# A change to a kernel

A Trainium2 kernel in raw Bass. Each change is traced through the code before it is run; then its result is given, and at the end why.

## The inputs

From the reference program:

~~~python
kernel_name = 'mk_flamingo_gated_d1_seqx_r4_4a05f3'
~~~

The reference program's inputs, by name, type and shape:

~~~text
x: float32 [16, 100, 256]
ctx_1024: float32 [16, 361, 256]
g_xattn: float32 [1]
g_ffn: float32 [1]
L0_xattn_Wq: float32 [256, 256]
L0_xattn_bq: float32 [256]
L0_xattn_Wk: float32 [256, 256]
L0_xattn_bk: float32 [256]
L0_xattn_Wv: float32 [256, 256]
L0_xattn_bv: float32 [256]
L0_xattn_Wh: float32 [256, 256]
L0_xattn_bh: float32 [256]
L0_ffn_norm_w: float32 [256]
L0_ffn_w1: float32 [1024, 256]
L0_ffn_w3: float32 [1024, 256]
L0_ffn_w2: float32 [256, 1024]
L0_ffn_gate_w: float32 [8, 256]
L0_ffn_a1: float32 [8, 16, 256]
L0_ffn_b1: float32 [8, 1024, 16]
L0_ffn_a3: float32 [8, 16, 256]
L0_ffn_b3: float32 [8, 1024, 16]
L0_ffn_a2: float32 [8, 16, 1024]
L0_ffn_b2: float32 [8, 256, 16]
~~~

## The kernel

This version passes the check below. Parts that the changes do not touch are left out, as marked.

~~~python
from contextlib import ExitStack
import concourse.bass as bass
from concourse import mybir
ALU = mybir.AluOpType
ACT = mybir.ActivationFunctionType
F32 = mybir.dt.float32
F32R = mybir.dt.float32r
U32 = mybir.dt.uint32
I32 = mybir.dt.int32
AX = mybir.AxisListType
B, S, D = 16, 100, 256
T, TP = 361, 362
H, DH = 16, 16
KT = D // 128
# ... lines 15 to 20 left out
CS = 4 * S
NC = B // 4
E_, R, F = 8, 16, 1024
FT = F // 128
ER = E_ * R
LN_EPS, RMS_EPS = 1e-5, 1e-6
def spread(ap, axis, n):
    return ap.broadcast_to([n if i == axis else w for i, w in enumerate(ap.shape)])
def program(nc, x, ctxT, g_x, g_f, wqT, bq, wkT, bk, wvT, bv, whT, bh,
            norm_w, w1T, w3T, w2T, agT, b1T, b3T, a2T, b2T, out):
    es = ExitStack()
    with es:
        sb = lambda n, s, d=F32: es.enter_context(nc.sbuf_tensor(n, s, d))
        sem = lambda n: es.enter_context(nc.semaphore(n))
        o_dram = nc.dram_tensor("o_dram", [B, H * S, DH], F32, kind="Internal").ap()
        v_dram = nc.dram_tensor("v_dram", [H * S, DH], F32, kind="Internal").ap()
        q_dram = nc.dram_tensor("q_dram", [2, 128, NC, 4 * KT * S], F32, kind="Internal").ap()
# ... lines 38 to 66 left out
        with ExitStack() as early:
            sb0 = lambda n, s, d=F32: early.enter_context(nc.sbuf_tensor(n, s, d))
# ... lines 69 to 71 left out
            qn = sb0("qn", [128, 2, 2, 4, KT, S], F32R)
# ... lines 73 to 112 left out
        tth, ttl, uth, utl, mk, wbT = [[None] * 2 for _ in range(6)]
        tth[0] = sb("tth0", [128, KT, CS], F32R)
        ttl[0] = sb("ttl0", [128, KT, CS], F32R)
        uTh = sb("uTh", [ER, 2, CS], F32R)
        uTl = sb("uTl", [ER, 2, CS], F32R)
        wbT[0] = sb("wbT0", [128, 2, CS])
        sil = sb("sil", [128, 2, CS])
        uth[0] = sb("uth0", [ER, 4, CS], F32R)
        utl[0] = sb("utl0", [ER, 4, CS], F32R)
        mk[0] = sb("mk0", [ER, 2, CS])
        md = sb("md", [ER, CS])
# ... lines 124 to 133 left out
        fo = sb("fo", [128, 2, CS])
        zm = sb("zm", [ER, CS])
        mk[1] = sb("mk1", [ER, 2, CS])
        wbT[1] = sb("wbT1", [128, 2, CS])
        uth[1] = sb("uth1", [ER, 4, CS], F32R)
        utl[1] = sb("utl1", [ER, 4, CS], F32R)
        ps = [es.enter_context(nc.psum_tensor(f"bank{i}", [128, 512], F32)) for i in range(8)]
        pS, pT, pO, pP = ps[0:2], ps[2:5], ps[5], ps[6:8]
        pY, pU, pZ = ps[0:2], ps[2:4], ps[4:6]
        later = NC - 1
        bG = [ps[6]] + [ps[6]] * later
        bU = [(ps[1], ps[0])] + [(ps[7], ps[6])] * later
        bI = [(ps[6], ps[1])] + [(ps[6], ps[7])] * later
# ... lines 147 to 152 stand in the diff
        lo_half, hi_half = slice(0, F // 2), slice(F // 2, F)
        lo_f, hi_f = slice(0, FT // 2), slice(FT // 2, FT)
# ... lines 155 to 158 left out
                       (a2[:, fs], a2h[:, fs], a2l[:, fs]), (w2[:, fs], w2h[:, fs], w2l[:, fs])]
        names = ("wq_in wk_in wv_in w_in sm_in cr_a cr_b exp_ok xo xi zero craw_ok ident_ok st0 st1 st2 st3 rstd_ok nmr_ok xb_ok xn_ok xn1_ok xnT_t xnT_ok ones va_ok "
# ... lines 161 to 167 stand in the diff
        kst = [[sem(f"s_kst{i}_{g}") for g in range(4)] for i in range(3)]
        klst = [[sem(f"s_klst{i}_{g}") for g in range(4)] for i in range(3)]
# ... lines 170 to 174 left out
        x_in = [sem(f"s_x_in{i}") for i in range(NC)]
        ctx_in = [sem(f"s_ctx_in{i}") for i in range(2)]
        q_out = [sem(f"s_q_out{i}") for i in range(2)]
# ... lines 178 to 181 left out
        def wait(eng, name, value):
            s = m[name] if isinstance(name, str) else name
            if isinstance(value, int) and value <= 0:
                return
            eng.wait_ge(s, value)
# ... lines 187 to 194 left out
        def _(sp):
# ... lines 196 to 212 left out
            def body(i):
                if i == -2:
                    for hl in range(2):
                        sp.wait_ge(m[("q_h", "q_l")[hl]], KT)
                        sp.dma_start(q_dram[hl, :, 0, 0:KT * S], qn[:, 0, hl, 0].rearrange("p j s -> p (j s)").bitcast(F32)).then_inc(q_first, 16)
                    sp.wait_ge(m["act_kh"], KT)
                    k_stack(0, 0)
                    sp.wait_ge(m["zero"], 3)
                    sp.wait_ge(q_first, 32)
                    src = q_dram[0].rearrange("(g o p) c s -> o p g c s", g=4, o=2)
                    for row in (0, 64):
                        for odd in range(2):
                            sp.dma_start(QS[0][row + DH * odd:row + DH * odd + DH, :, odd, :, :].rearrange("p g j s -> p g (j s)").bitcast(F32),
                                         src[odd][:, :, 0, 0:KT * S]).then_inc(qs0, 16)
                    for g in range(1, 4):
                        k_stack(0, g)
                    sp.wait_ge(m["q_l"], 2 * KT)
# ... lines 230 to 238 stand in the diff
                    for g in range(2, 4):
                        k_stack(1, g)
                    sp.dma_start(v_dram.rearrange("(h s) d -> h s d", h=H), spread(bv.rearrange("(h o d) -> h o d", h=H, o=1), 1, S)).then_inc(m["w_in"], 16)
                    sp.dma_start(wh[:], whT).then_inc(m["w_in"], 16)
                if has_k(i) and i >= 0:
                    wait(sp, "pe_st", i * UN)
                    sp.wait_ge(m["pe_s"], i * H + H)
                    sp.wait_ge(m["act_kh"], KT * (i + 3))
# ... lines 247 to 250 left out
                if has_o(i):
                    wait(sp, "dve_on", i)
                    sp.dma_start(o_dram[i - 1].rearrange("(h s) d -> s h d", h=H), on[:]).then_inc(m["xo"], 16)
# ... lines 254 to 272 left out
        def _(pool):
# ... lines 274 to 280 left out
            def low_w(w):
                pool.wait_ge(m["wkv_h"], w + 1)
                nc.gpsimd.tensor_tensor(wkv[:, w, 1], wst[:, w], wkv[:, w, 0].bitcast(F32), ALU.subtract).then_inc(m["wkv_l"], 1)
            def ctx_low(b):
                if b == 1:
                    pool.wait_ge(m["ctx_ha"], 1)
                else:
                    pool.wait_ge(m["ctx_h"], b if b else 1)
                nc.gpsimd.tensor_tensor(cth[:, b % 2, 1], craw[:, b % 2], cth[:, b % 2, 0].bitcast(F32), ALU.subtract).then_inc(m["ctx_l"], 1)
            def q_load(b, row, hl):
                src = q_dram[hl].rearrange("(g o p) c s -> o p g c s", g=4, o=2)[:, :, :, b // 4, b % 4 * KT * S:(b % 4 + 1) * KT * S]
                for odd in range(2):
                    pool.dma_start(QS[b % 3][row + DH * odd:row + DH * odd + DH, :, odd, :, :].rearrange("p g j s -> p g (j s)").bitcast(F32),
                                   src[odd]).then_inc(qst[b % 3], 16)
# ... lines 295 to 303 stand in the diff
                    (b1s[:, lo_half], b1T[:, lo_half]), (b3s[:, lo_half], b3T[:, lo_half]), (a2[:, lo_f], a2T[:, lo_f]), (ag[:], agT), (b2s[:], b2T))
            def late_load(n):
                if n == 0:
                    pool.wait_ge(q_out[0], 64)
                    pool.wait_ge(q_out[1], 64)
                dst, src = late[n]
                pool.dma_start(dst, src).then_inc(m["fw_in"], 16)
# ... lines 311 to 323 stand in the diff
                if i >= -1 and i + 4 < B:
                    ctx_load(i + 4)
                if i == -1:
                    k_stack_low(1)
                if i >= -1 and has_k(i):
                    wait(pool, "pe_st", i * UN)
                    wait(pool, q_out[((i + 2) // 4) % 2], 32 * ((i + 2) // 8 + 1))
# ... lines 331 to 346 left out
                if i == -1:
                    pool.dma_start(bhs[:], spread(bh.rearrange("(o d) -> o d", o=1), 0, S)).then_inc(m["sm_in"], 16)
                    pool.dma_start(gx[:], spread(g_x.rearrange("(o d) -> o d", o=1), 0, 128)).then_inc(m["sm_in"], 16)
                    pool.dma_start(gf[:], spread(g_f.rearrange("(o d) -> o d", o=1), 0, 128)).then_inc(m["sm_in"], 16)
                    pool.dma_start(nw[:], norm_w).then_inc(m["sm_in"], 16)
            def w_low(p):
                whole_w, high, low = pieces[p]
                pool.wait_ge(m["a_w"], p + 1)
# ... lines 355 to 363 stand in the diff
                    pool.wait_ge(m["a_uh"], 2 * n + 2)
                nc.gpsimd.tensor_tensor((uth, utl)[low][n % 2][:, 2:4], (uTh, uTl)[low][:].bitcast(F32),
                                        spread(md[:].rearrange("p (o s) -> p o s", o=1), 1, 2), ALU.mult).then_inc(m["p_u1"], 1)
            def slot_low(g, slot):
                pool.wait_ge(m["a_awh"], 2 * g + slot + 1)
                nc.gpsimd.tensor_tensor(awl[:, g % 2, slot], hb[:, slot], awh[:, g % 2, slot].bitcast(F32), ALU.subtract).then_inc(m["p_awl"], 1)
            def sum_low(g):
                pool.wait_ge(m["a_sh"], g + 1)
                nc.gpsimd.tensor_tensor(awsl[:, g % 2], aws[:], awsh[:, g % 2].bitcast(F32), ALU.subtract).then_inc(m["p_sl"], 1)
            for i in STEPS:
# ... lines 374 to 377 left out
                    w_low(2)
# ... lines 379 to 387 stand in the diff
                c, f = g // FT, g % FT
                if c + 1 < NC and f == 6:
                    second_u(c + 1, 0)
                slot_low(g, 0)
                if g < LAST:
                    slot_low(g, 1)
                    sum_low(g)
                if c + 1 < NC:
# ... lines 396 to 400 left out
        def _(act):
# ... lines 402 to 410 left out
            def ctx_high():
                act.wait_ge(ctx_in[1], 16)
                act.wait_ge(m["craw_ok"], 1)
                nc.scalar.activation(cth[:, 1, 0], craw[:, 1], ACT.Copy).then_inc(m["ctx_ha"], 1)
# ... lines 415 to 423 left out
            def q_high(c, j):
                act.wait_ge(m["q_mm"], c * KT + j + 1)
                wait(act, q_out[c % 2], 32 * (c // 2))
                if c == 2:
                    act.wait_ge(q_first, 32)
                nc.scalar.activation(qn[:, c % 2, 0, :, j, :], pT[j][:, 0:CS].rearrange("p (b s) -> p b s", b=4), ACT.Identity, bias=bqs[:, j:j + 1]).then_inc(m["q_h"], 1)
            def q_store(c):
                act.wait_ge(m["q_l"], c * KT + 2 * KT)
                for hl in range(2):
                    act.dma_start(q_dram[hl, :, c, :], qn[:, c % 2, hl].rearrange("p b j s -> p (b j s)").bitcast(F32)).then_inc(q_out[c % 2], 16)
            def k_high(b, j):
# ... lines 435 to 437 left out
                        wait(act, kst[(b - 2) % 3][g], stacked(32, b - 2, (b - 2) % 3))
# ... lines 439 to 445 stand in the diff
                                     ACT.Copy).then_inc(m["act_v"], 1)
# ... lines 447 to 449 left out
            def row_copy(b, half):
                act.wait_ge(m["pe_cT"], 2 * b + half + 1)
                wait(act, ("cr_a", "cr_b")[half], 16 * b)
                nc.scalar.activation(crow[:, half, :], row_bank(b, half)[0:H // 2, 0:S], ACT.Copy).then_inc(m["act_c"], 1)
            def row_send(b, half):
                act.wait_ge(m["act_c"], 2 * b + half + 1)
                act.dma_start(QS[b % 3][96:97, 2 * half:2 * half + 2, :, :, :].rearrange("o a b c d -> o (a b c d)").bitcast(F32),
                              crow[:, half, :].bitcast(F32)).then_inc(m[("cr_a", "cr_b")[half]], 16)
            def expo(b, u):
                n = b * UN + u
                t = u % NT
                act.wait_ge(m["pe_st"], n + 1)
# ... lines 462 to 472 stand in the diff
                act.wait_ge(m["st3"], n + 1)
# ... lines 474 to 487 left out
            k_high(0, 1)
# ... lines 489 to 518 stand in the diff
                    act.wait_ge(m["fw_in"], 8 * 16)
                    act.wait_ge(m["pe_v"], NT * B)
                    act.wait_ge(m["pe_st"], (B - 2) * UN)
                if p == 7:
                    act.wait_ge(m["fw2_in"], 6 * 16)
                nc.scalar.activation(high, whole_w, ACT.Copy).then_inc(m["a_w"], 1)
            def normed_x(n, k):
                b = 4 * n + k
                act.wait_ge(m["nw"], 13 if n < 2 else 26)
                wait(act, "pe_t1", 2 * n)
                nc.scalar.activation(tx[:, k], xs[:, b, :], ACT.Identity, bias=nms[:, b:b + 1], scale=scl[:, b:b + 1]).then_inc(m["a_tx"], 1)
            def tokens_high(n, j):
# ... lines 531 to 533 left out
                bank = pX[n][j]
# ... lines 535 to 539 left out
            def u_high(n, a):
                act.wait_ge(m["pe_u"], 2 * n + a + 1)
                nc.scalar.activation(uTh[:, a], bU[n][a][:, 0:CS], ACT.Copy).then_inc(m["a_uh"], 1)
            def silu(g, slot):
                n = 2 * g + slot
                act.wait_ge(m["pe_h1"], n + 1)
                wait(act, "d_hb", n - 1)
                nc.scalar.activation(sil[:, slot], pU[0][:, 0:CS], ACT.Silu).then_inc(m["a_sil"], 1)
            def slot_high(g, slot):
                act.wait_ge(m["d_aw"], 2 * g + slot + 1)
                wait(act, "pe_z", g - 1)
                nc.scalar.activation(awh[:, g % 2, slot], hb[:, slot], ACT.Copy).then_inc(m["a_awh"], 1)
            def sum_high(g):
                act.wait_ge(m["d_aws"], g + 1)
                wait(act, "pe_fy", g - 1)
                nc.scalar.activation(awsh[:, g % 2], aws[:], ACT.Copy).then_inc(m["a_sh"], 1)
# ... lines 556 to 561 stand in the diff
                    wait(act, "pe_pv", i * UN)
                    wait(act, "pe_oT", i - 1)
                    nc.scalar.activation(osb[:].rearrange("p q s -> p (q s)"), pO[:, 0:CS], ACT.Copy).then_inc(m["act_o"], 1)
                row_out(i, 1)
                expo(i, 0)
                if has_k(i):
                    k_high(b, 0)
                expo(i, 1)
# ... lines 570 to 610 left out
                if i == B - 2:
                    w_high(2)
                    w_high(3)
            def last_step(i):
                row_out(i, 1)
                expo(i, 0)
                act.wait_ge(m["pe_pv"], i * UN)
                act.wait_ge(m["pe_oT"], i - 1)
# ... lines 619 to 643 stand in the diff
            last_step(B - 1)
# ... lines 645 to 654 stand in the diff
                if more and f < 2 and c:
                    normed_x(c + 1, 2 * f)
                    normed_x(c + 1, 2 * f + 1)
# ... lines 658 to 661 left out
                if g:
# ... lines 663 to 668 stand in the diff
                    sum_high(g)
# ... lines 670 to 672 left out
                if more and f == 4:
# ... lines 674 to 679 stand in the diff
            nc.vector.memset(craw[:, :, :, T:TP], 0.0).then_inc(m["craw_ok"], 1)
            nc.vector.memset(KS[0][96:97].bitcast(F32), 1.0).then_inc(m["ones"], 1)
            def ctx_high(b):
                if b == 0:
                    dve.wait_ge(ctx_in[0], 16)
                else:
                    dve.wait_ge(ctx_sw[b % 2], 16 * (b // 2))
                    dve.wait_ge(m["pe_v"], NT * (b - 1))
                nc.vector.tensor_copy(cth[:, b % 2, 0], craw[:, b % 2]).then_inc(m["ctx_h"], 1)
# ... lines 689 to 694 left out
            def spread_of(n, b0, b1):
                dve.wait_ge(m["st0"], b1)
                for b in range(b0, b1):
                    nc.vector.bn_aggr(mv[:, b, :], stats[:, b, :]).then_inc(m["st1"], 1)
                dve.wait_ge(m["st1"], b1)
                nc.vector.tensor_scalar(rv[:, b0:b1], mv[:, b0:b1, 1], LN_EPS, None, ALU.add).then_inc(m["st2"], 1)
                dve.wait_ge(m["st2"], n + 1)
                nc.vector.reciprocal(rv[:, b0:b1], rv[:, b0:b1]).then_inc(m["st3"], 1)
            def shift_of(n, b0, b1):
                dve.wait_ge(m["rstd_ok"], n + 1)
                nc.vector.scalar_tensor_tensor(nmr[:, b0:b1], mv[:, b0:b1, 0], -1.0, rstd[:, b0:b1], ALU.mult, ALU.mult).then_inc(m["nmr_ok"], 1)
                dve.wait_ge(m["nmr_ok"], n + 1)
            def normed(b0, b1):
                for b in range(b0, b1):
                    nc.vector.tensor_scalar(xn[:, b % 8, :], xs[:, b, :], rstd[:, b:b + 1], nmr[:, b:b + 1],
                                            ALU.mult, ALU.add).then_inc(m["xn_ok"], 1)
            def q_low(c, j, r=slice(0, 4)):
                dve.wait_ge(m["q_h"], c * KT + j + 1)
                nc.vector.scalar_tensor_tensor(qn[:, c % 2, 1, r, j, :], pT[j][:, r.start * S:r.stop * S].rearrange("p (b s) -> p b s", b=r.stop - r.start),
                                               bqs[:, j:j + 1], qn[:, c % 2, 0, r, j, :].bitcast(F32),
                                               ALU.add, ALU.subtract).then_inc(m["q_l"], 1)
            def k_low(b, j):
                dve.wait_ge(m["act_kh"], KT * b + j + 1)
                if j == 0 and b > 1:
                    for g in range(4):
                        wait(dve, klst[(b - 2) % 3][g], stacked(16, b - 2, (b - 2) % 3))
                nc.vector.scalar_tensor_tensor(kn[:, b % 2, 1, j, :], pP[(1, 0)[j]][:, 0:TP], bks[:, j:j + 1],
                                               kn[:, b % 2, 0, j, :].bitcast(F32), ALU.add, ALU.subtract).then_inc(m["dve_kl"], 1)
            def variance(b):
                dve.wait_ge(m["dve_x1"], b + 1)
                nc.vector.bn_stats(stats[:, b, :], xs[:, b, :]).then_inc(m["g0"], 1)
                dve.wait_ge(m["g0"], b + 1)
                nc.vector.bn_aggr(mv[:, b, :], stats[:, b, :]).then_inc(m["g1"], 1)
# ... lines 728 to 748 left out
            def tokens_low(n, j):
                dve.wait_ge(m["a_tth"], 2 * n + j + 1)
                bank = pX[n][j]
# ... lines 752 to 768 left out
            def w_low(p):
                whole_w, high, low = pieces[p]
                dve.wait_ge(m["a_w"], p + 1)
                nc.vector.tensor_tensor(low, whole_w, high.bitcast(F32), ALU.subtract).then_inc(m["d_w"], 1)
            def weights_of_two(n):
                dve.wait_ge(m["pe_w"], n + 1)
                for slot, half in ((0, 0.5), (1, -0.5)):
                    nc.vector.tensor_scalar(wbT[n % 2][:, slot], bW[n][:, 0:CS], half, 0.5, ALU.mult, ALU.add).then_inc(m["d_wb"], 1)
            def u_low(n, a):
                dve.wait_ge(m["a_uh"], 2 * n + a + 1)
                nc.vector.tensor_tensor(uTl[:, a], bU[n][a][:, 0:CS], uTh[:, a].bitcast(F32), ALU.subtract).then_inc(m["d_ul"], 1)
            def masks(n):
                dve.wait_ge(m["pe_ix"], n + 1)
                for slot in range(2):
                    nc.vector.tensor_scalar(mk[n % 2][:, slot], bI[n][slot][:, 0:CS], erow[:, 0:1], 2.0,
                                            ALU.is_equal, ALU.mult).then_inc(m["d_mk"], 1)
            def first_u(n, low):
                dve.wait_ge(m["d_mk"], 2 * n + 2)
# ... lines 787 to 792 stand in the diff
                dve.wait_ge(m["pe_h3"], n + 1)
                wait(dve, "a_awh", n - 1)
                wait(dve, "p_awl", n - 1)
                nc.vector.tensor_tensor(hb[:, slot], sil[:, slot], pU[1][:, 0:CS], ALU.mult).then_inc(m["d_hb"], 1)
            def weighted(g, slot):
                n = 2 * g + slot
                dve.wait_ge(m["d_hb"], n + 1)
                if g % FT == 0 and slot == 0:
                    dve.wait_ge(m["d_wb"], 2 * (g // FT) + 2)
                nc.vector.tensor_tensor(hb[:, slot], hb[:, slot], wbT[g // FT % 2][:, slot], ALU.mult).then_inc(m["d_aw"], 1)
            def summed(g):
                dve.wait_ge(m["d_aw"], 2 * g + 2)
                wait(dve, "a_sh", g)
                wait(dve, "p_sl", g)
                nc.vector.tensor_tensor(aws[:], hb[:, 0], hb[:, 1], ALU.add).then_inc(m["d_aws"], 1)
            def slot_low_last():
                dve.wait_ge(m["a_awh"], 2 * LAST + 2)
                dve.wait_ge(m["pe_z"], LAST - 1)
                nc.vector.tensor_tensor(awl[:, LAST % 2, 1], hb[:, 1], awh[:, LAST % 2, 1].bitcast(F32), ALU.subtract).then_inc(m["d_al"], 1)
            def low_rank_last(slot):
                dve.wait_ge(m["pe_z"], LAST + slot + 1)
                dve.wait_ge(m["pe_out"], 2 * (NC - 1))
                nc.vector.tensor_tensor(zt[:, slot], pZ[slot][:, 0:CS], mk[(NC - 1) % 2][:, slot], ALU.mult).then_inc(m["d_zt"], 1)
            def low_rank(c):
                dve.wait_ge(m["pe_z"], FT * (c + 1))
                wait(dve, "pe_out", 2 * c)
                for slot in range(2):
                    nc.vector.tensor_tensor(zt[:, slot], pZ[slot][:, 0:CS], mk[c % 2][:, slot], ALU.mult).then_inc(m["d_zt"], 1)
                dve.wait_ge(m["d_zt"], 2 * c + 2)
                wait(dve, "pe_b2", 2 * c)
# ... lines 823 to 829 stand in the diff
                nc.vector.scalar_tensor_tensor(xb, ps[6 + pair][0:S, 0:2 * D], tgf[0:S, :], xb, ALU.mult, ALU.add).then_inc(m["f_out"], 1)
            def shares(i):
                dve.wait_ge(m["pe_oT"], i)
                o3 = pP[1][0:S, :].rearrange("p (h c) -> p h c", c=32)
                nc.vector.reciprocal(rz[:].rearrange("p (h o) -> p h o", o=1), o3[:, :, DH:VW]).then_inc(m["dve_rz"], 1)
            def quotient(i):
                o3 = pP[1][0:S, :].rearrange("p (h c) -> p h c", c=32)
                dve.wait_ge(m["dve_rz"], i)
                wait(dve, "xo", 16 * (i - 1))
                nc.vector.tensor_tensor(on[:], o3[:, :, 0:DH], spread(rz[:].rearrange("p (h o) -> p h o", o=1), 2, DH),
                                        ALU.mult).then_inc(m["dve_on"], 1)
            def turned_o(i):
                dve.wait_ge(m["pe_onT"], i)
                nc.vector.tensor_copy(ot[:].rearrange("p k s -> p (k s)"), pP[1][:, 0:KT * S]).then_inc(m["dve_ot"], 1)
# ... lines 844 to 848 left out
            def head(b, h):
                n = b * H + h
                dve.wait_ge(m["pe_s"], n + 1)
                if h % 8 == 0:
                    wait(dve, "pe_cT", 2 * b - 1 + h // 8)
                pos = h // 4 * 4 + h % 2 * 2 + h % 4 // 2
                nc.vector.tensor_reduce(nmax[:, pos:pos + 1], pS[h % 2][0:S, 0:T], AX.X, ALU.max, negate=True).then_inc(m["dve_s"], 1)
# ... lines 856 to 868 left out
            spread_of(1, 4, 8)
            q_low(0, 1, slice(0, 1))
            shift_of(1, 4, 8)
            normed(4, 6)
            k_low(0, 0)
            k_low(0, 1)
            normed(6, 8)
            q_low(0, 0, slice(1, 4))
# ... lines 877 to 901 stand in the diff
            q_low(3, 0)
            head(0, 13)
            q_low(3, 1)
            head(0, 14)
            head(0, 15)
            def body(i):
                b = i + 2
                head(i + 1, 0)
# ... lines 910 to 953 left out
            def last_step(i):
# ... lines 955 to 960 left out
                variance(12)
                masks(0)
                turned_o(i)
# ... lines 964 to 971 stand in the diff
            dve.wait_ge(m["tgf_ok"], 1)
            for g in range(NC * FT):
                c, f = g // FT, g % FT
                more = c + 1 < NC
                gated(g, 0)
# ... lines 977 to 982 stand in the diff
                if g == 1:
                    variance(14)
# ... lines 985 to 995 left out
                if g < LAST:
# ... lines 997 to 1002 stand in the diff
                    added(c - 1, 0)
# ... lines 1004 to 1006 left out
                if g == 4:
                    variance(15)
# ... lines 1009 to 1026 left out
            dve.wait_ge(m["d_zt"], 2 * NC)
            dve.wait_ge(m["pe_b2"], 2 * (NC - 1))
            nc.vector.tensor_tensor(zm[:], zt[:, 0], zt[:, 1], ALU.add).then_inc(m["d_zm"], 1)
            out_half(NC - 1)
            added(NC - 1, 0)
            added(NC - 1, 1)
        @block.tensor
        def _(pe):
            mm = nc.tensor.matmul
            pe.wait_ge(m["ident_ok"], 2)
            def turn(n):
                if n == 1:
# ... lines 1039 to 1046 stand in the diff
                        last = nc.tensor.transpose((pT[2], pO)[n % 2][:, (k * KT + j) * S:(k * KT + j + 1) * S],
                                                   xn[:, (2 * n + k) % 8, j * 128:(j + 1) * 128], ident[0:S, 0:S])
                last.then_inc(m["xnT_t"], 1)
            def q_proj(c, j):
# ... lines 1051 to 1053 left out
                if c:
                    pe.wait_ge(m["q_l"], c * KT + j + 1)
# ... lines 1056 to 1059 left out
            def k_proj(b, j):
                if j == 0:
                    pe.wait_ge(m["wkv_l"], 1)
                    pe.wait_ge(m["ctx_l"], b + 1)
                k_part(b, j, 0, 6)
            def k_part(b, j, p0, p1):
                for p in range(p0, p1):
                    (hw, hc), k = TERMS[p // KT], p % KT
                    last = mm(pP[(1, 0)[j]][:, 0:TP], wkv[:, 0, hw, k, j * 128:(j + 1) * 128],
                              cth[:, b % 2, hc, k, :], start=p == 0, stop=p == 5)
                if p1 == 6:
                    last.then_inc(m["pe_k"], 1)
# ... lines 1072 to 1078 stand in the diff
                              wkv[:, 1, hw, k, :], start=p == 0, stop=p == 5)
                if p1 == 6:
                    last.then_inc(m["pe_v"], 1)
            def s_head(b, h):
                n = b * H + h
                g, j = h // 4, h % 4 // 2
                if h == 0:
                    if b == 0:
                        pe.wait_ge(qs0, 64)
                    wait(pe, qst[b % 3], stacked(QD, b, b % 3) - (64 if b % 3 == 0 else 0))
                if h % 4 == 0:
                    wait(pe, kst[b % 3][g], stacked(32, b, b % 3))
                    wait(pe, klst[b % 3][g], stacked(16, b, b % 3))
                if b == 0 and h < 2:
                    pe.wait_ge(m["act_v"], h + 1)
                wait(pe, "dve_s", n - 1)
                mm(pS[h % 2][0:S, 0:TP], QS[b % 3][0:96, g, h % 2, j, :], KS[b % 3][0:96, g, j, :],
                   start=True, stop=True).then_inc(m["pe_s"], 1)
# ... lines 1097 to 1100 left out
            def st_unit(b, u):
                n = b * UN + u
                q, t = u // NT, u % NT
                if u == 0:
                    wait(pe, "cr_a", 16 * (b + 1))
                if u == UN // 2:
                    wait(pe, "cr_b", 16 * (b + 1))
                wait(pe, "act_e", n - 2)
                for j in range(KT):
                    last = mm(pT[u % 3][0:TW[t], j * 2 * S:(j + 1) * 2 * S],
                              KS[b % 3][:, q, j, T0[t]:T0[t] + TW[t]],
                              QS[b % 3][:, q, :, j, :], start=True, stop=True)
                last.then_inc(m["pe_st"], 1)
# ... lines 1114 to 1134 left out
            def on_turn(i):
                if has_s(i):
                    wait(pe, "act_c", 2 * i + 3)
                elif has_o(i):
                    wait(pe, "dve_on", i)
                else:
                    wait(pe, "dve_x1", i - 2)
                wait(pe, "xi", 16 * i)
                for j in range(KT):
                    last = nc.tensor.transpose(pP[1][:, j * S:(j + 1) * S],
                                               xr[:, j * 128:(j + 1) * 128], ident[0:S, 0:S])
                last.then_inc(m["pe_onT"], 1)
            def y_proj(i):
                wait(pe, "dve_ot", i)
                if i == 1:
                    pe.wait_ge(m["w_in"], 2 * 16)
                for k in range(KT):
                    last = mm(pP[1][0:S, 0:D], ot[:, k, :], wh[:, k, :], start=k == 0, stop=k == KT - 1)
                last.then_inc(m["pe_y"], 1)
            tt, ut, agw = (tth, ttl), (uth, utl), (agx[:, 0], agx[:, 1])
            def token_turn(n, j):
                bank = pX[n][j]
# ... lines 1157 to 1182 left out
            def u_proj(n):
                for a in range(2):
                    if a and n:
                        pe.wait_ge(m["d_lg"], n + 1)
                    elif a:
                        pe.wait_ge(m["act_c"], 2 * B)
                    for t, (hw, hc) in enumerate(TERMS):
                        for j in range(KT):
                            last = mm(bU[n][a][:, 0:CS], agw[hw][:, j, E_ + a * ER:E_ + (a + 1) * ER],
                                      tt[hc][n % 2][:, j, :], start=t + j == 0, stop=t + j == 3)
                    last.then_inc(m["pe_u"], 1)
            def index_turn(n):
                pe.wait_ge(m["d_ul"], 2 * n + 2)
                pe.wait_ge(m["d_ix"], n + 1)
                for slot in range(2):
                    for k in range(4):
# ... lines 1199 to 1205 stand in the diff
                last.then_inc(m["pe_w"], 1)
            def up(g, a):
                c, f = g // FT, g % FT
                fs = slice(f * 128, (f + 1) * 128)
# ... lines 1210 to 1214 left out
                if a == 0:
                    wait(pe, "a_sil", 2 * g)
                else:
                    wait(pe, "d_hb", 2 * g)
# ... lines 1219 to 1221 left out
                if f == 0 and a == 0:
                    pe.wait_ge(m["d_u0"], 2 * c + 2)
                for t, (hw, hc) in enumerate(TERMS):
                    last = mm(pU[a][:, 0:CS], up_b[a][hw][:, fs], ut[hc][c % 2][:, a, :], start=False, stop=t == 2)
                last.then_inc(m[("pe_h1", "pe_h3")[a]], 1)
            def delta(g, a):
                c, f = g // FT, g % FT
                fs = slice(f * 128, (f + 1) * 128)
                if a == 0:
                    pe.wait_ge(m["a_sil"], 2 * g + 1)
# ... lines 1232 to 1238 stand in the diff
            def low(g):
                c, f = g // FT, g % FT
# ... lines 1241 to 1247 left out
                pe.wait_ge(m["a_awh"], 2 * g + 2)
# ... lines 1249 to 1251 left out
                pe.wait_ge(m["p_awl"], 2 * g + 2)
# ... lines 1253 to 1272 left out
            def low_last(slot):
# ... lines 1274 to 1277 left out
                if slot:
                    pe.wait_ge(m["d_al"], 1)
                else:
                    pe.wait_ge(m["p_awl"], 2 * LAST + 1)
                mm(pZ[slot][:, 0:CS], a2h[:, f, :], awl[:, LAST % 2, slot], start=False, stop=True).then_inc(m["pe_z"], 1)
            def down_last(slot):
                for half in range(2):
                    ds = slice(half * 128, (half + 1) * 128)
                    for t, (hw, hc) in enumerate(TERMS):
                        mm(pY[half][:, 0:CS], (w2h, w2l)[hw][:, FT - 1, ds], (awh, awl)[hc][:, LAST % 2, slot], start=False, stop=False)
            def out_turn_last():
                pe.wait_ge(m["d_wb"], 2 * NC)
                pe.wait_ge(m["a_fo"], NC)
                for k in range(4):
# ... lines 1292 to 1297 stand in the diff
                        last.then_inc(m["pe_out"], 1)
            def down_low(c):
                pe.wait_ge(m["d_zm"], c + 1)
                for half in range(2):
                    mm(pY[half][:, 0:CS], b2s[:, half * 128:(half + 1) * 128], zm[:], start=False, stop=True).then_inc(m["pe_b2"], 1)
            def out_turn(c):
                pe.wait_ge(m["a_fo"], c + 1)
                pe.wait_ge(m["d_fo"], c + 1)
                pe.wait_ge(m["d_wb"], 2 * min(c + 2, NC))
# ... lines 1307 to 1312 left out
            for _ in range(34):
                nc.tensor.transpose(pP[0][:, 0:128], ident[:], ident[:])
# ... lines 1315 to 1318 left out
            k_proj(0, 0)
            k_proj(0, 1)
# ... lines 1321 to 1366 stand in the diff
            pe.wait_ge(m["q_l"], KT * NC + KT)
            def body(i):
                b = i + 2
                s_head(i + 1, 0)
                wait(pe, "act_v", min(NT * (i + 2), NT * B))
                wait(pe, "act_c", 2 * i)
# ... lines 1373 to 1375 left out
                if has_k(i):
                    if i == 2:
                        pe.wait_ge(m["tbh_ok"], 1)
                    pe.wait_ge(m["act_c"], 2 * i + 1)
# ... lines 1380 to 1445 left out
            def last_step(i):
                pe.wait_ge(m["act_v"], NT * B)
                pe.wait_ge(m["act_c"], 2 * i)
                row_turn(i, 1)
                st_unit(i, 0)
                st_unit(i, 1)
# ... lines 1452 to 1473 stand in the diff
            for g in range(NC * FT):
# ... lines 1475 to 1480 left out
                if g == 1:
                    y_proj(B)
                if c and f == 1:
                    down_low(c - 1)
                if g:
                    low(g - 1)
# ... lines 1487 to 1495 stand in the diff
                    on_turn(B + g)
                if c and f == 1:
                    out_turn(c - 1)
                if n < NC:
# ... lines 1500 to 1550 left out
~~~

## The check

Each version is built for the chip and then run in the instruction-level simulator with its race detector on. The run must end, and the outputs must be finite and agree with the reference within bounds. A version can fail by a data race, a semaphore race, a deadlock, NaN or inf, wrong values, a read of memory that it has not written, or a refusal by the build. The simulator fills memory that was never written with NaN and refuses most reads of bytes that still belong to an earlier tile. The race detector takes semaphore waits and drains, with what follows from them, as order. Queue order serves between TensorE's matmuls and transposes, except in the row-tile case below; on another engine it does not order a compute instruction's write after an earlier compute instruction's read, whatever the distance. It also counts as data races, when nothing orders them, two engines on one PSUM bank and 32-partition quadrant, reads included; two matmuls from different row tiles of one tiling mode into one bank and quadrant; and two Pool instructions in which different Q7 cores both read or both write the same 16 partitions, the cores being counted from each operand's start partition. A wait on an engine's compute instruction covers its earlier compute instructions. Most reads of SBUF or PSUM bytes last written under another tensor's name are refused, padding included.

## Change 1, to the kernel above

~~~diff
--- before.py
+++ after.py
@@ -147,6 +147,7 @@
         bW = [ps[0]] + [ps[6]] * later
         pX = [(ps[6], ps[6])] + [ps[6:8]] * later
         row_bank = lambda b, half: ps[0] if (b, half) == (B - 1, 1) else pP[(1, 0)[half]]
+        v_bank = lambda b, t: (pS[0], pS[1], pP[1])[t] if b == 0 else pP[(1, 0, 1)[t]] if b == 1 else pP[0]
         LAST = NC * FT - 1
         TERMS = ((0, 0), (1, 0), (0, 1))
         up_w, up_b = ((w1h, w1l), (w3h, w3l)), ((b1h, b1l), (b3h, b3l))
@@ -161,7 +162,7 @@
                  "q_mm q_h q_l tg_ok bh_ok tbh_ok wkv_h wkv_l ctx_ha ctx_h ctx_l pe_k act_kh dve_kl pe_v act_v "
                  "pe_cT act_c pe_s dve_s pe_st act_e pe_pv act_o pe_oT dve_rz dve_on pe_onT dve_ot pe_y dve_x1 done "
                  "fw_in fw2_in iota_ok erow_s erow_ok tgf_ok g0 g1 nw a_w p_w a_tx pe_t1 a_tth d_ttl pe_g d_lg d_max d_idx d_dm d_ix d_w silu_ok a_th "
-                 "pe_u a_uh d_ul pe_ix d_mk p_md pe_w d_wb d_u0 p_u1 pe_h1 pe_h3 a_sil d_hb d_aw a_awh p_awl d_aws a_sh p_sl d_al "
+                 "pe_u a_uh d_ul pe_ix d_mk p_md pe_w d_wb d_u0 d_md d_u1 p_u1 pe_h1 pe_h3 a_sil d_hb d_aw a_awh p_awl d_aws a_sh p_sl d_al "
                  "pe_z d_zt d_zm pe_fy pe_b2 a_fo d_fo pe_out f_out").split()
         m = {n: sem("s_" + n) for n in names}
         QD = 6 * 16
@@ -230,9 +231,6 @@
                     for hl in range(2):
                         sp.dma_start(q_dram[hl, :, 0, KT * S:], qn[:, 0, hl, 1:].rearrange("p b j s -> p (b j s)").bitcast(F32)).then_inc(q_out[0], 16)
                 if i == -1:
-                    sp.wait_ge(m["q_l"], 3 * KT)
-                    for hl in range(2):
-                        sp.dma_start(q_dram[hl, :, 1, :], qn[:, 1, hl].rearrange("p b j s -> p (b j s)").bitcast(F32)).then_inc(q_out[1], 16)
                     sp.wait_ge(m["act_kh"], KT * 2)
                     for g in range(2):
                         k_stack(1, g)
@@ -295,9 +293,9 @@
             def ctx_load(b):
                 wait(pool, "ctx_l", b - 1)
                 pool.dma_start(craw[:, b % 2, :, 0:T], ctxT[b]).then_inc(ctx_sw[b % 2], 16)
-            def k_stack_low(b):
+            def k_stack_low(b, groups=range(4)):
                 pool.wait_ge(m["dve_kl"], KT * b + KT)
-                for g in range(4):
+                for g in groups:
                     pool.dma_start(KS[b % 3][64:96, g, :, :].rearrange("p j t -> p (j t)").bitcast(F32),
                                    kn[32 * g:32 * g + 32, b % 2, 1, :, :].rearrange("p j t -> p (j t)").bitcast(F32)).then_inc(klst[b % 3][g], 16)
             late = ((w1[:, :, lo_half], w1T[:, :, lo_half]), (w3[:, :, lo_half], w3T[:, :, lo_half]), (w2[:, lo_f], w2T[:, lo_f]),
@@ -311,13 +309,14 @@
             ctx_low(0)
             low_w(0)
             low_w(1)
+            k_stack_low(0, range(1))
             pool.wait_ge(m["zero"], 3)
             pool.wait_ge(q_first, 32)
             src = q_dram[1].rearrange("(g o p) c s -> o p g c s", g=4, o=2)
             for odd in range(2):
                 pool.dma_start(QS[0][32 + DH * odd:32 + DH * odd + DH, :, odd, :, :].rearrange("p g j s -> p g (j s)").bitcast(F32),
                                src[odd][:, :, 0, 0:KT * S]).then_inc(qst[0], 16)
-            k_stack_low(0)
+            k_stack_low(0, range(1, 4))
             ctx_low(1)
             ctx_load(2)
             def body(i):
@@ -355,9 +354,10 @@
                 nc.gpsimd.tensor_tensor(low, whole_w, high.bitcast(F32), ALU.subtract).then_inc(m["p_w"], 1)
             def second(n):
                 pool.wait_ge(m["d_mk"], 2 * n + 2)
+                pool.wait_ge(m["d_u1"], 2)
                 nc.gpsimd.tensor_tensor(md[:], mk[n % 2][:, 1], mk[n % 2][:, 0], ALU.subtract).then_inc(m["p_md"], 1)
             def second_u(n, low):
-                pool.wait_ge(m["p_md"], n + 1)
+                pool.wait_ge(m["p_md"], n)
                 if low:
                     pool.wait_ge(m["d_ul"], 2 * n + 2)
                 else:
@@ -379,9 +379,6 @@
                 if i == B - 1:
                     w_low(3)
                     w_low(4)
-            second(0)
-            second_u(0, 0)
-            second_u(0, 1)
             w_low(5)
             w_low(6)
             for g in range(NC * FT):
@@ -439,7 +436,7 @@
                 nc.scalar.activation(kn[:, b % 2, 0, j, :], pP[(1, 0)[j]][:, 0:TP], ACT.Identity,
                                      bias=bks[:, j:j + 1]).then_inc(m["act_kh"], 1)
             def v_out(b, t):
-                bank = (pS[0], pS[1], pT[2])[t] if b == 0 else pP[1] if b == 1 and t == 1 else pP[0]
+                bank = v_bank(b, t)
                 act.wait_ge(m["pe_v"], NT * b + t + 1)
                 nc.scalar.activation(va[0:TW[t], b % 3, t, :, 0:DH],
                                      bank[0:TW[t], 0:D].rearrange("p (h d) -> p h d", h=H),
@@ -462,11 +459,11 @@
                 wait(act, "pe_pv", n - UN + 1)
                 nc.scalar.activation(pt[0:TW[t], u, :], pT[u % 3][0:TW[t], 0:CS], ACT.Exp,
                                      scale=float(DH) ** -0.5).then_inc(m["act_e"], 1)
-            def normed(c):
+            def normed(c, k0, k1):
                 act.wait_ge(m["xnT_t"], 2 * c - 2)
                 act.wait_ge(m["nmr_ok"], 3)
                 act.wait_ge(m["xn_ok"], 6)
-                for b in range(4 * c, 4 * c + 4):
+                for b in range(4 * c + k0, 4 * c + k1):
                     nc.scalar.activation(xn[:, b % 8, :], xs[:, b, :], ACT.Identity, bias=nmr[:, b:b + 1],
                                          scale=rstd[:, b:b + 1]).then_inc(m["xn_ok"], 1)
             def rooted(n, b0, b1):
@@ -489,30 +486,32 @@
             act.wait_ge(m["va_ok"], 1)
             v_out(0, 0)
             v_out(0, 1)
-            v_out(0, 2)
             turned(2)
             turned(3)
+            v_out(0, 2)
             ctx_high()
             q_high(1, 0)
             q_high(1, 1)
             rooted(2, 8, B)
             k_high(1, 0)
+            normed(2, 0, 2)
             k_high(1, 1)
-            normed(2)
+            normed(2, 2, 4)
+            v_out(1, 0)
+            v_out(1, 1)
             turned(4)
             turned(5)
+            q_store(1)
+            v_out(1, 2)
+            normed(3, 0, 4)
             q_high(2, 0)
             row_out(0, 0)
             q_high(2, 1)
-            v_out(1, 0)
-            normed(3)
-            v_out(1, 1)
             turned(6)
             turned(7)
             nc.scalar.activation(warm_e[:], nmr[:, 0:1], ACT.Exp).then_inc(m["exp_ok"], 1)
             q_high(3, 0)
             q_high(3, 1)
-            v_out(1, 2)
             def w_high(p):
                 whole_w, high, low = pieces[p]
                 if p == 0:
@@ -556,6 +555,9 @@
             def out_half(c):
                 act.wait_ge(m["pe_b2"], 2 * c + 1)
                 nc.scalar.activation(fo[:, 0], pY[0][:, 0:CS], ACT.Copy).then_inc(m["a_fo"], 1)
+            def out_half_last():
+                act.wait_ge(m["pe_b2"], 2 * NC)
+                nc.scalar.activation(fo[:, 1, 2 * S:], pY[1][:, 2 * S:CS], ACT.Copy).then_inc(m["a_fo"], 1)
             def body(i):
                 b = i + 2
                 if has_o(i):
@@ -619,25 +621,20 @@
                 nc.scalar.activation(osb[:].rearrange("p q s -> p (q s)"), pO[:, 0:CS], ACT.Copy).then_inc(m["act_o"], 1)
                 expo(i, 1)
                 expo(i, 2)
+                expo(i, 3)
+                expo(i, 4)
+                expo(i, 5)
                 halves_of_weight(0)
                 w_high(4)
                 u_high(0, 0)
-                expo(i, 3)
-                expo(i, 4)
                 u_high(0, 1)
-                expo(i, 5)
                 expo(i, 6)
                 expo(i, 7)
+                expo(i, 8)
                 w_high(5)
-                normed_x(1, 0)
-                normed_x(1, 1)
-                expo(i, 8)
                 expo(i, 9)
                 expo(i, 10)
                 expo(i, 11)
-                w_high(6)
-                normed_x(1, 2)
-                normed_x(1, 3)
                 nc.scalar.activation(warm_s[:], nmr[:, 0:1], ACT.Silu).then_inc(m["silu_ok"], 1)
             for i in range(0, B - 1):
                 body(i)
@@ -645,10 +642,14 @@
             act.wait_ge(m["pe_pv"], B * UN)
             act.wait_ge(m["pe_oT"], B - 1)
             nc.scalar.activation(osb[:].rearrange("p q s -> p (q s)"), pO[:, 0:CS], ACT.Copy).then_inc(m["act_o"], 1)
+            normed_x(1, 0)
+            normed_x(1, 1)
             for g in range(NC * FT):
                 c, f = g // FT, g % FT
                 more = c + 1 < NC
                 silu(g, 0)
+                if g == 0:
+                    w_high(6)
                 if c == 0 and 1 <= f < 4:
                     w_high(5 + 2 * f)
                     w_high(6 + 2 * f)
@@ -663,6 +664,8 @@
                     slot_high(g, 0)
                 silu(g, 1)
                 if g == 0:
+                    normed_x(1, 2)
+                    normed_x(1, 3)
                     slot_high(g, 0)
                 slot_high(g, 1)
                 if g < LAST:
@@ -674,6 +677,7 @@
                     u_high(c + 1, 0)
                     u_high(c + 1, 1)
             out_half(NC - 1)
+            out_half_last()
         @block.vector
         def _(dve):
             nc.vector.memset(va[:, :, :, :, DH:VW], 1.0).then_inc(m["va_ok"], 1)
@@ -787,6 +791,14 @@
                 dve.wait_ge(m["d_ul"], 2 * n + 2)
                 nc.vector.tensor_tensor((uth, utl)[low][n % 2][:, 0:2], (uTh, uTl)[low][:].bitcast(F32),
                                         spread(mk[n % 2][:, 0:1], 1, 2), ALU.mult).then_inc(m["d_u0"], 1)
+            def second_mask():
+                dve.wait_ge(m["d_mk"], 2)
+                nc.vector.tensor_tensor(md[:], mk[0][:, 1], mk[0][:, 0], ALU.subtract).then_inc(m["d_md"], 1)
+            def second_u(low):
+                dve.wait_ge(m["d_md"], 1)
+                dve.wait_ge(m["d_ul"], 2)
+                nc.vector.tensor_tensor((uth, utl)[low][0][:, 2:4], (uTh, uTl)[low][:].bitcast(F32),
+                                        spread(md[:].rearrange("p (o s) -> p o s", o=1), 1, 2), ALU.mult).then_inc(m["d_u1"], 1)
             def gated(g, slot):
                 n = 2 * g + slot
                 dve.wait_ge(m["a_sil"], n + 1)
@@ -823,7 +835,8 @@
                 nc.vector.tensor_tensor(zm[:], zt[:, 0], zt[:, 1], ALU.add).then_inc(m["d_zm"], 1)
             def out_half(c):
                 dve.wait_ge(m["pe_b2"], 2 * c + 2)
-                nc.vector.tensor_copy(fo[:, 1], pY[1][:, 0:CS]).then_inc(m["d_fo"], 1)
+                w = slice(0, 2 * S if c == NC - 1 else CS)
+                nc.vector.tensor_copy(fo[:, 1, w], pY[1][:, w]).then_inc(m["d_fo"], 1)
             def added(c, pair):
                 dve.wait_ge(m["pe_out"], 2 * c + pair + 1)
                 xb = xs[:, 4 * c + 2 * pair:4 * c + 2 * pair + 2, :].rearrange("p b d -> p (b d)")
@@ -877,25 +890,25 @@
             q_low(0, 1, slice(1, 4))
             stat(2)
             stat(3)
-            q_low(1, 0)
-            q_low(1, 1)
+            spread_of(2, 8, B)
             head(0, 0)
             head(0, 1)
-            spread_of(2, 8, B)
+            shift_of(2, 8, B)
             head(0, 2)
+            k_low(1, 0)
             head(0, 3)
-            shift_of(2, 8, B)
-            k_low(1, 0)
             head(0, 4)
+            k_low(1, 1)
+            q_low(1, 0)
             head(0, 5)
-            k_low(1, 1)
+            q_low(1, 1)
             head(0, 6)
             head(0, 7)
+            head(0, 8)
+            ctx_high(2)
             q_low(2, 0)
-            head(0, 8)
+            head(0, 9)
             q_low(2, 1)
-            head(0, 9)
-            ctx_high(2)
             head(0, 10)
             head(0, 11)
             head(0, 12)
@@ -964,8 +977,9 @@
                 first_u(0, 0)
                 first_u(0, 1)
                 first_sum(i)
-                weights_of_two(0)
-                variance(13)
+                second_mask()
+                second_u(0)
+                second_u(1)
             for i in range(0, B - 1):
                 body(i)
             last_step(B - 1)
@@ -977,6 +991,7 @@
                 if g == 0:
                     shares(B)
                     quotient(B)
+                    weights_of_two(0)
                 if g == 1:
                     first_sum(B)
                 weighted(g, 0)
@@ -997,6 +1012,8 @@
                     summed(g)
                 if g < 2:
                     turned_o(B + g)
+                if g == 0:
+                    variance(13)
                 if c and f == 0:
                     low_rank(c - 1)
                 if c and f == 1:
@@ -1039,8 +1056,6 @@
                     pe.wait_ge(m["xn1_ok"], 2)
                 else:
                     pe.wait_ge(m["xn_ok"], 2 * n + 2 if n == 0 else 2 * n)
-                if n == 2:
-                    pe.wait_ge(m["act_v"], 3)
                 wait(pe, "xnT_ok", n - 1)
                 for k in range(2):
                     for j in range(KT):
@@ -1072,7 +1087,7 @@
             def v_proj(b, t):
                 v_part(b, t, 0, 6)
             def v_part(b, t, p0, p1):
-                bank = (pS[0], pS[1], pT[2])[t] if b == 0 else pP[1] if b == 1 and t == 1 else pP[0]
+                bank = v_bank(b, t)
                 for p in range(p0, p1):
                     (hw, hc), k = TERMS[p // KT], p % KT
                     last = mm(bank[0:TW[t], 0:D], cth[:, b % 2, hc, k, T0[t]:T0[t] + TW[t]],
@@ -1199,7 +1214,10 @@
                         last = nc.tensor.transpose(bI[n][slot][:, k * S:(k + 1) * S], spread(pk[:, slot, k:k + 1], 1, 128), ident[0:S, 0:S])
                 last.then_inc(m["pe_ix"], 1)
             def weight_turn(n):
-                pe.wait_ge(m["d_mk"], 2 * n + 2)
+                if n:
+                    pe.wait_ge(m["d_mk"], 2 * n + 2)
+                else:
+                    pe.wait_ge(m["d_ul"], 2)
                 pe.wait_ge(m["a_th"], n + 1)
                 for k in range(4):
                     last = nc.tensor.transpose(bW[n][:, k * S:(k + 1) * S], spread(th[:, k:k + 1], 1, 128), ident[0:S, 0:S])
@@ -1232,7 +1250,8 @@
                 else:
                     pe.wait_ge(m["d_hb"], 2 * g + 1)
                 if f == 0 and a == 0:
-                    pe.wait_ge(m["p_u1"], 2 * c + 2)
+                    wait(pe, "p_u1", 2 * c)
+                    pe.wait_ge(m["d_u1"], 2)
                 for t, (hw, hc) in enumerate(TERMS):
                     last = mm(pU[a][:, 0:CS], up_b[a][hw][:, fs], ut[hc][c % 2][:, 2 + a, :], start=False, stop=t == 2, skip_group_check=True)
                 last.then_inc(m[("pe_h1", "pe_h3")[a]], 1)
@@ -1292,6 +1311,8 @@
                     nc.tensor.transpose(ps[6 + k // 2][0:S, k % 2 * D:k % 2 * D + 128], fo[:, 0, k * S:(k + 1) * S], ident[:])
                 pe.wait_ge(m["d_fo"], NC)
                 for k in range(4):
+                    if k == 2:
+                        pe.wait_ge(m["a_fo"], NC + 1)
                     col = k % 2 * D + 128
                     last = nc.tensor.transpose(ps[6 + k // 2][0:S, col:col + 128], fo[:, 1, k * S:(k + 1) * S], ident[:])
                     if k % 2:
@@ -1321,46 +1342,50 @@
             pe.wait_ge(m["wkv_l"], 2)
             v_proj(0, 0)
             v_proj(0, 1)
-            v_proj(0, 2)
             turn(2)
             turn(3)
+            pe.wait_ge(m["dve_kl"], 1)
+            v_proj(0, 2)
             q_proj(1, 0)
             q_proj(1, 1)
             s_head(0, 0)
             s_head(0, 1)
-            pe.wait_ge(m["dve_kl"], 1)
-            k_proj(1, 0)
+            pe.wait_ge(m["act_v"], 3)
+            pe.wait_ge(m["ctx_ha"], 1)
+            k_part(1, 0, 0, 4)
             s_head(0, 2)
+            pe.wait_ge(m["ctx_l"], 2)
+            k_part(1, 0, 4, 6)
             s_head(0, 3)
             pe.wait_ge(m["dve_kl"], 2)
             k_proj(1, 1)
             s_head(0, 4)
+            pe.wait_ge(m["dve_kl"], 3)
+            v_proj(1, 0)
             s_head(0, 5)
+            pe.wait_ge(m["dve_kl"], 4)
+            v_proj(1, 1)
             s_head(0, 6)
             turn(4)
             turn(5)
             s_head(0, 7)
+            pe.wait_ge(m["act_v"], 4)
+            v_proj(1, 2)
+            s_head(0, 8)
             q_proj(2, 0)
-            s_head(0, 8)
-            pe.wait_ge(m["dve_kl"], 3)
+            s_head(0, 9)
+            pe.wait_ge(m["act_v"], 6)
             row_turn(0, 0)
             q_proj(2, 1)
-            s_head(0, 9)
-            pe.wait_ge(m["dve_kl"], 4)
-            v_proj(1, 0)
             s_head(0, 10)
             s_head(0, 11)
-            pe.wait_ge(m["act_c"], 1)
-            v_proj(1, 1)
-            s_head(0, 12)
             turn(6)
             turn(7)
+            s_head(0, 12)
             q_proj(3, 0)
             s_head(0, 13)
             q_proj(3, 1)
             s_head(0, 14)
-            pe.wait_ge(m["act_v"], 4)
-            v_proj(1, 2)
             s_head(0, 15)
             pe.wait_ge(ones_in, 32)
             pe.wait_ge(m["xnT_ok"], 2 * NC)
@@ -1452,22 +1477,22 @@
                 st_unit(i, 2)
                 gate(0)
                 o_turn(i)
-                u_proj(0)
                 st_unit(i, 3)
                 st_unit(i, 4)
                 st_unit(i, 5)
+                u_proj(0)
                 st_unit(i, 6)
                 st_unit(i, 7)
+                st_unit(i, 8)
                 index_turn(0)
-                on_turn(i)
-                st_unit(i, 8)
+                weight_turn(0)
                 st_unit(i, 9)
                 st_unit(i, 10)
+                on_turn(i)
                 st_unit(i, 11)
-                weight_turn(0)
-                y_proj(i)
                 for u in range(UN):
                     pv_unit(i, u)
+                y_proj(i)
             for i in range(0, B - 1):
                 body(i)
             last_step(B - 1)
@@ -1487,9 +1512,12 @@
                 delta(g, 0)
                 if g == 2:
                     y_proj(B + 1)
+                if g == LAST:
+                    delta(g, 1)
                 if g:
                     down(g - 1, 0)
-                delta(g, 1)
+                if g < LAST:
+                    delta(g, 1)
                 if g:
                     down(g - 1, 1)
                 if g < 2:
~~~

### Trace

1. Hunks in order.
- `v_bank`: V of batch 0 in pS[0], pS[1], pP[1]; batch 1 in pP[1], pP[0], pP[1].
- New semaphores `d_md`, `d_u1`.
- SP loses the chunk 1 `q_dram` store (wait `q_l` 3*KT, `q_out[1]`).
- Pool: `k_stack_low` split by groups; `second` waits `d_u1` 2; `second_u` waits `p_md` n; the n=0 calls are removed.
- ACT: `v_out` uses `v_bank`; `normed` split; prologue reordered with `q_store(1)`; `out_half_last`; `last_step` reordered; `normed_x(1,*)` and `w_high(6)` moved into the FFN loop.
- DVE: `second_mask` and `second_u` (md, uth/utl[0]); `out_half` narrowed for the last chunk; prologue reordered; `weights_of_two(0)` and `variance(13)` moved.
- PE: `turn(2)` loses the `act_v` 3 wait; `weight_turn(0)` waits `d_ul` 2; `delta` waits changed; `out_turn_last` waits `a_fo` NC+1; prologue, `last_step` and the LAST trip reordered.

2. Constants: KT=2, CS=400, NC=4, FT=8, LAST=31. NT=3 follows from the three-entry `v_bank` tuples. pS=ps[0:2], pT=ps[2:5], pO=ps[5], pP=ps[6:8], pY=ps[0:2].

3. pP[1] (ps[7]) in the prologue. Is each writer ordered after the previous reader?
- `k_proj(0,0)` writes it; `k_low(0,0)` reads it (`dve_kl`=1) after `act_kh`. PE waits `dve_kl` 1 before `v_proj(0,2)`.
- `v_out(0,2)` gives `act_v`=3; PE waits 3 before `k_part(1,0,0,4)`. With TERMS, p=0..3 use hc=0 only (cth high, `ctx_ha` 1); p=4,5 use hc=1 after `ctx_l` 2.
- `k_low(1,0)` gives `dve_kl`=3, waited before `v_proj(1,0)`. `v_out(1,0)` gives `act_v`=4, waited before `v_proj(1,2)`.
- pP[0]: `dve_kl` 2 precedes `k_proj(1,1)`, `dve_kl` 4 precedes `v_proj(1,1)`. `row_turn(0,0)` targets pP[1] after `act_v` 6, which is `v_out(1,2)`.
The chain is closed at each link. The `act_v` 3 wait dropped from `turn(2)` guarded pT[2], which no longer holds V.

4. A cycle in the prologue? DVE order: `head(0,2)`, `k_low(1,0)`, `head(0,3)`, `head(0,4)`, `k_low(1,1)`, `q_low(1,*)`. `k_low(1,0)` needs `act_kh` 3, which needs `pe_k` 3, issued after `s_head(0,2)`; that waits `dve_s` 1. `s_head(0,4)` waits `dve_s` 3, given by `head(0,2)`. ACT `k_high(1,0)` follows `rooted(2)`, which waits `st3` 3 from `spread_of(2)`, now before `head(0,0)`. `normed(2,0,2)` waits `nmr_ok` 3 from `shift_of(2)` after `head(0,1)`. `q_store(1)` waits `q_l` 6; the count is four chunk 0 calls plus `q_low(1,0)`, `q_low(1,1)`, matching the removed 3*KT. `q_low(1,1)` follows `head(0,5)`, needing `s_head(0,5)`, which PE issues before `turn(4)`. `s_head(0,4)` waits `klst[0][1]` from Pool, issued after `q_first`, which needs `q_h`/`q_l` 2. No cycle appears in the printed lines. `q_proj(2,0)` waits `q_l` 5, met by `q_low(1,0)`, before overwriting pT[0].

5. The md and uth[0] move. `second_mask` waits `d_mk` 2, writes md; `second_u` waits `d_md` 1 and `d_ul` 2; `d_ul` 2 follows `u_low(0,1)`, which waited `a_uh` 2, so uTh is written. `d_u1` ends at 2. Pool `second(1)` overwrites md after `d_u1` 2 and brings `p_md` to 1; `second_u(1,*)` waits 1; `second_u(3,*)` waits 3. `delta` at c=1 waits `p_u1` 2, at c=3 waits 6: two increments per Pool chunk, consistent. Both SBUF inputs start at partition 0. The overwrite of uTh by `u_high(1,*)` follows `pe_u` 3, which PE issues after `delta(0,0)` waited `d_u1` 2. Closed.

6. `weight_turn(0)` writes bW[0]=ps[0]. The last reader is `u_low(0,1)` on bU[0][1]=ps[0], so `d_ul` 2 is the right wait. `weights_of_two(0)` now reads ps[0] at g=0, before `weighted(0,0)` which waits `d_wb` 2 on the same engine. The next PE write to ps[0] is `down(0,*)` into pY, whose waits are left out; the data it needs descends from `d_aw`, after `d_wb` 2. Not a visible fault.

7. `variance(13)` moves to g=0 after `turned_o(B)`; it waits `dve_x1` 14, and `first_sum(i)` in `last_step` stands earlier on DVE. The body of `first_sum` is left out. `normed_x(1,*)` reads batches 4..7 and waits `nw` 13 and `pe_t1` 2. `w_high(6)` at g=0 feeds Pool `w_low(6)`, which precedes `slot_low(0,0)`; ACT issues it right after `silu(0,0)`. Whether `up(0,0)` needs piece 6 is in lines left out.

8. The tail. PE `down_low(3)` increments `pe_b2` to 7 (pY[0]) and 8 (pY[1]).
- ACT `out_half(3)`: waits `pe_b2` 7, reads pY[0]; `a_fo`=4.
- ACT `out_half_last`: `act.wait_ge(m["pe_b2"], 2 * NC)`, that is 8, then reads `pY[1][:, 2 * S:CS]`, columns 200..399 of ps[1], all 128 partitions.
- DVE `out_half(3)`: `dve.wait_ge(m["pe_b2"], 2 * c + 2)`, also 8, then reads `pY[1][:, w]` with w=0..199, the same bank ps[1], all 128 partitions.
Does anything order these two reads? Before its copy DVE runs the zm add (waits `d_zt` 8, `pe_b2` 6) and the `pe_b2` 8 wait; it has no wait on `a_fo`. `pe_b2` 8 comes from a matmul that depends on `d_zm`, and ACT's read comes after it, so no earlier DVE wait can cover `a_fo` 5. ACT waits only on `pe_b2` 8; `d_fo` 4 follows that value and ACT never waits on it. ACT's preceding instruction, `out_half(3)`, waits only on PE. Both reads are released by one increment and nothing links them.
The Trainium skill, PSUM page, states that two different engines on one bank and quadrant collide, ScalarE read against VectorE read included, even at disjoint columns. The check counts two engines on one bank and quadrant as a data race, reads included. Before the change pY[1] was read by DVE alone. This is an unordered pair on every schedule.

9. Remaining tail lines. The fo writes are disjoint: DVE `fo[:, 1, 0:200]`, ACT `fo[:, 1, 200:400]`. PE waits `d_fo` 4 for k=0,1 and `a_fo` 5 at k=2, so the values would be complete. At g=31 `delta(31,1)` moves before `down(30,0)`; it waits `d_hb` 63, which needs `a_sil` 63 and `pe_h3` 63 from `up`/`delta(31,0)`, and `p_awl` 61; none needs `down(30,*)` in the printed lines.

10. Weighing. The prologue bank chains and the semaphore counts close; some waits in steps 6 and 7 are not printed and give no finding. No new memory, and the new operands are legal for their engines. The one fault the printed lines show is in step 8: ACT and DVE read bank ps[1] with no order between them. The forecast is a data race, a PSUM bank conflict at the end of the kernel.

Verdict before the run: it fails with a data race (chance of passing: 4 in 100).

### Result

The version failed with a data race.

~~~text
PsumBankConflict: PSUM bank conflict (core 0): Activation READ(bank1) and the earlier DVE READ(bank1) both use PSUM bank 1, partitions 0-31, and nothing orders them: the earlier instruction is DVE instruction #752 and engine Activation is only synchronized with DVE instructions through #751.
Prior Instruction I-4508 : DVE TensorCopy wait:S[s_pe_b2]>=8 out=[dt.float32@fo_set+400:[[800, 128], [1, 200]]] in=[dt.float32@bank1_set:[[512, 128], [1, 200]]]  update:S[s_d_fo]++1
Current Instruction I-2661 : ACT Activation wait:S[s_pe_b2]>=8 out=[dt.float32@fo_set+600:[[800, 128], [1, 200]]] in=[dt.float32@bank1_set+200:[[512, 128], [1, 200]], 0, 1, 0] func=ActivationFunctionType.Copy  update:S[s_a_fo]++1
~~~

## Trying a fix

Step 8 found this: DVE #752 is `out_half(3)`, and ACT's `out_half_last` reads the same bank1 after `pe_b2` 8 alone, synchronized only through #751. ACT must also wait for `d_fo` to reach NC, which that copy increments; the column split stays.

~~~diff
--- before.py
+++ after.py
@@ -558,4 +558,5 @@
             def out_half_last():
                 act.wait_ge(m["pe_b2"], 2 * NC)
+                act.wait_ge(m["d_fo"], NC)
                 nc.scalar.activation(fo[:, 1, 2 * S:], pY[1][:, 2 * S:CS], ACT.Copy).then_inc(m["a_fo"], 1)
             def body(i):
~~~

`d_fo` rises once per chunk, so NC = 4 comes from the DVE copy named in the message, and its bank read ends before ACT's begins. DVE's last copy waits on `pe_b2`, not on `a_fo` 5, so no cycle forms. PE still waits for both before its transposes. The conflict stood at the end of the kernel, so little remains behind it; a fault in another left-out line is the small residual risk. Chance of passing: 91 in 100.

The patched version passed the check.

The run confirms that making ACT wait for `d_fo` at `NC` removes the conflict and that no deadlock follows; the patched version was not run on a chip. This cures the fault and gives up only the overlap of the two copies from `ps[1]`. The forecast's "PE still waits for both before its transposes" is too wide: `a_fo` at `NC + 1` is waited for only at `k == 2` of the second loop. DVE could wait for ACT instead.

## Why change 1 failed

The deciding rule is in the check's statement and in the Trainium skill, "PSUM — Partial Sum Buffer": two engines on one bank and 32-partition quadrant collide, read against read included, even at disjoint columns. In the original kernel DVE alone made this copy, and ACT copied `pY[0]`, another bank. A chip could be harmed too if the two reads overlap in time: the page reports a collision error and mostly wrong data for overlapping readers.

The trace in hindsight. The forecast was right, by the real cause. Step 8 decided it. Step 1 is false in saying that all of `normed_x(1,*)` moved into the FFN loop: `normed_x(1, 0)` and `normed_x(1, 1)` now stand before that loop, and only `normed_x(1, 2)` and `normed_x(1, 3)` are inside it, at `g == 0`. Step 9 is false in "needs `a_sil` 63 and `pe_h3` 63 from `up`/`delta(31,0)`": `delta(31,0)` increments `pe_h1`, and `pe_h3` 63 comes from `up(31,1)`. Its "`p_awl` 61" is right: `d_hb` 63 comes from `gated(31,0)`, n=62, which waits `p_awl` at n-1 = 61. Steps 4, 6 and 7 rested partly on left-out lines (`k_stack`, `down`, `first_sum`, `up`). The patched version keeps those reorderings and passed, so the simulator finds no fault there. No second fault was named, and none showed.

To carry over. When a PSUM evacuation is split between ScalarE and VectorE, check that the two parts lie in different banks or quadrants, or that semaphore waits, direct or through another engine, order one part after the other; disjoint columns behind one shared TensorE wait do not separate them.
